# Multi-stage graph neural network ending in masked multi-head neighbour attention

A Trainium2 kernel in Tile, and a series of changes to it. Each change is traced through the code, then its result is given.

The kernel runs its graph stages over 25 blocks of up to 128 nodes, with a padded neighbour count `KS[j]` per block; the function `L23` does a neighbour sum and then multi-head attention. In the attention stage, GpSimd gathers rows of `qvt` into twelve `g3` buffers, four neighbours to a tile, and `score` multiplies them by the block's key row on the Vector engine. After a block's last group a generator, `epil3`, is queued; each step of `tick` advances it to its next `yield`, and it reads the same `g3` tiles a second time, sums the weighted values in PSUM with identity matmuls and hands over to `post3` for the residual block and the scatter. Tile orders all accesses and gives out slots, so the order in which the Python code emits the generator steps decides which slots can come free; the counters `vg` and `vd` keep at most twelve tiles outstanding.

## The kernel

This version passes the check below. Parts that the changes do not touch are left out, as marked.

~~~python
from contextlib import ExitStack
import numpy as np
import concourse.bass as bass
import concourse.tile as tile
from concourse import mybir
from concourse._compat import with_exitstack
F32 = mybir.dt.float32
BF = mybir.dt.bfloat16
I32 = mybir.dt.int32
AF = mybir.ActivationFunctionType
OP = mybir.AluOpType
AX = mybir.AxisListType
PSUM = bass.MemoryType.PSUM
DRAM = bass.MemoryType.DRAM
N = 3125
E = 53125
D = 256
T = 25
KS = [42, 24, 22, 21, 20, 20, 19, 18, 18, 17, 17, 17, 16, 16, 15, 15, 14, 14, 14, 13, 13, 12, 11, 10, 9]
NRS = [128] * 24 + [53]
SO = [sum(KS[:j]) for j in range(T)]
S = sum(KS)
EP, EC = 125, 425
PADF = 48
EPS = 1e-5
KP = [k + 1 for k in KS]
def windows(kp, nr):
    nch = -(-nr * kp // 128)
    win = []
    for c in range(nch):
        n0 = 128 * c // kp
        n1 = min((128 * c + 127) // kp, nr - 1)
        win.append((n0, n1))
    return win
WIN = [windows(KP[j], NRS[j]) for j in range(T)]
NCH = [len(w) for w in WIN]
WID = [max(b - a + 1 for a, b in w) for w in WIN]
CO = [sum(NCH[:j]) for j in range(T)]
SC = sum(NCH)
# ... lines 40 to 44 left out
MTOT = _o
def emask_np():
    m = np.zeros((128, MTOT), np.float32)
    for j in range(T):
        kp, o, w = KP[j], MOFF[(KP[j], NRS[j])], WID[j]
        for c, (n0, n1) in enumerate(WIN[j]):
            for e in range(128):
                n = (128 * c + e) // kp
                if n <= n1:
                    m[e, o + c * w + n - n0] = 1.0
    return m
def extra():
    return {"emask": emask_np()}
ORD3 = [22, 0] + list(range(1, 22)) + [23, 24]
def bc(t, free, off=0, parts=None):
    a = t if isinstance(t, bass.AP) else t[:]
    p = list(a.ap[0])
    if parts is not None:
        p = [p[0], parts]
    return bass.AP(tensor=a.tensor, offset=a.offset + off, ap=[p] + [list(f) for f in free])
class Kern:
    def __init__(self, tc, ins, out, stop=None):
        self.tc, self.nc, self.i, self.out, self.stop = tc, tc.nc, ins, out, stop
        self.done = False
    def gather(self, out, table, idx, axis=0):
        self.nc.gpsimd.indirect_dma_start(
            out=out, out_offset=None, in_=table,
            in_offset=bass.IndirectOffsetOnAxis(ap=idx, axis=axis))
    def run(self):
        with ExitStack() as ctx:
            self.top(ctx)
    def top(self, ctx):
        tc, nc = self.tc, self.nc
        self.cst = ctx.enter_context(tc.tile_pool(name="cst", bufs=1))
        self.dr = ctx.enter_context(tc.tile_pool(name="dr", bufs=1, space=DRAM))
        self.constants()
        self.pos = self.cst.tile([128, S], I32, name="pos_nm")
        self.mask = self.cst.tile([128, S], F32, name="mask_nm")
        self.nperm = self.cst.tile([128, T], I32, name="nperm")
        self.nf = self.cst.tile([128, T], F32, name="nf")
        self.key = self.cst.tile([128, T], F32, name="keyp")
        self.flg = self.cst.tile([128, 2 * T + 5], F32, name="flg")
        nc.vector.memset(self.flg, 0.0)
        self.idxb = self.cst.tile([128, T], I32, name="idxb")
        self.etab = self.dr.tile([(2 * PADF + E) * 3], F32, name="etab")
        self.tabs = [self.dr.tile([T * 128, 257 if l == 0 else 256], F32, name=f"ptab{l}") for l in range(3)]
        self.x1t = self.dr.tile([T * 128, 256], F32, name="x1t")
        self.h1t = self.dr.tile([T * 128, 256], F32, name="h1t")
        self.yt = self.dr.tile([T * 128, 256], F32, name="yt")
        self.qvt = self.dr.tile([T * 128, 512], F32, name="qvt")
        self.kt = self.dr.tile([T * 128, 256], F32, name="kt")
        self.fl = [self.dr.tile([3, 128 * KP[j]], F32, name=f"fl{j}") for j in range(T)]
        self.xpc = ExitStack()
        xpp = self.xpc.enter_context(tc.tile_pool(name="xpp", bufs=1, side="right"))
        self.xp = [xpp.tile([128, D], F32, name=f"xp{j}") for j in range(T)]
        with ExitStack() as c0:
            self.xT = c0.enter_context(tc.tile_pool(name="xTp", bufs=1, side="right")).tile([128, 2, T * 128], F32, name="xT")
            with ExitStack() as c1:
# ... lines 103 to 105 left out
                ep = c0.enter_context(tc.tile_pool(name="em", bufs=1, side="right"))
                self.coef = ep.tile([128, SC, 16], F32, name="coef")
                self.emi = ep.tile([128, SC], I32, name="emi")
# ... lines 109 to 123 left out
        bad = self.cst.tile([1, 1], I32, name="bad")
        with tc.tile_pool(name="fin", bufs=1) as fp, tc.tile_pool(name="finp", bufs=1, space=PSUM) as fpp:
            fs = fp.tile([128, 1], F32, name="fs")
            nc.vector.tensor_reduce(fs, self.flg, AX.X, OP.add)
            ps = fpp.tile([1, 1], F32, name="fps")
# ... lines 129 to 134 left out
    def dump(self, tiles, key):
        if self.stop != key:
            return False
        for j in range(T):
            nr = NRS[j]
            self.scatter(tiles[j][:nr], j)
        self.done = True
        return True
    def scatter(self, src, j):
        nr = NRS[j]
        self.nc.gpsimd.indirect_dma_start(
            out=self.out, out_offset=bass.IndirectOffsetOnAxis(ap=self.nperm[:nr, j:j + 1], axis=0),
            in_=src, in_offset=None)
    def constants(self):
        nc, cst = self.nc, self.cst
        it = cst.tile([128, 128], I32, name="it_pf")
        nc.gpsimd.iota(it, pattern=[[1, 128]], base=0, channel_multiplier=-1)
        self.ident = cst.tile([128, 128], F32, name="ident")
        nc.vector.tensor_scalar(self.ident, it, 0.0, None, OP.is_equal)
        self.uincl = cst.tile([128, 128], F32, name="uincl")
        nc.vector.tensor_scalar(self.uincl, it, 0.0, None, OP.is_ge)
        self.ustr = cst.tile([128, 128], F32, name="ustr")
        nc.vector.tensor_scalar(self.ustr, it, 0.0, None, OP.is_gt)
        self.ltstr = cst.tile([64, 64], F32, name="ltstr")
        nc.vector.tensor_scalar(self.ltstr, it[:64, :64], 0.0, None, OP.is_lt)
        self.sh64 = cst.tile([64, 128], F32, name="sh64")
        nc.vector.tensor_scalar(self.sh64, it[:64, :], 64.0, None, OP.is_equal)
        self.ones = cst.tile([128, 128], F32, name="ones")
        nc.vector.memset(self.ones, 1.0)
        self.ioc = cst.tile([128, 128], F32, name="ioc")
        nc.gpsimd.iota(self.ioc, pattern=[[1, 128]], base=0, channel_multiplier=0,
                       allow_small_or_imprecise_dtypes=True)
        self.iocb = cst.tile([128, 128], BF, name="iocb")
        nc.vector.tensor_copy(self.iocb, self.ioc)
        self.iop = cst.tile([128, 1], F32, name="iop")
        nc.gpsimd.iota(self.iop, pattern=[[0, 1]], base=0, channel_multiplier=1,
                       allow_small_or_imprecise_dtypes=True)
        self.kcb = cst.tile([128, T], F32, name="kcb")
        for j in range(T):
            nc.vector.memset(self.kcb[:, j:j + 1], float((PADF - KS[j] - 1) * 3))
        self.real = cst.tile([128, T], F32, name="real")
        nc.vector.memset(self.real, 1.0)
        nc.vector.tensor_scalar(self.real[:, T - 1:T], self.iop, 53.0, None, OP.is_lt)
    def wL0(self, ctx):
        nc, tc = self.nc, self.tc
        wp = ctx.enter_context(tc.tile_pool(name="w0", bufs=1))
        self.w0 = [wp.tile([128, 2, 512], F32, name=f"w0_{l}") for l in range(3)]
        self.gam = wp.tile([128, 3, 2], F32, name="gam")
        self.bet = wp.tile([128, 3, 2], F32, name="bet")
# ... lines 184 to 186 left out
        with tc.tile_pool(name="w0l", bufs=2) as lp, tc.tile_pool(name="w0p", bufs=2, space=PSUM) as pp:
            for l in range(3):
                th = lp.tile([128, 2, 256], F32, name="th")
                ph = lp.tile([128, 2, 256], F32, name="ph")
# ... lines 191 to 193 left out
                for s, w in enumerate((th, ph)):
                    ps = pp.tile([128, 2, 256], F32, name="wps")
# ... lines 196 to 199 left out
    def pre(self, ctx):
        nc, tc = self.nc, self.tc
        p = ctx.enter_context(tc.tile_pool(name="pre", bufs=1))
        pp = ctx.enter_context(tc.tile_pool(name="prep", bufs=2, space=PSUM))
        p2 = ctx.enter_context(tc.tile_pool(name="prep2", bufs=2, space=PSUM))
        dsti = p.tile([EP, EC + 1], I32, name="dsti")
        nc.vector.memset(dsti[:, EC:EC + 1], -1)
        nc.sync.dma_start(dsti[:, :EC], self.i["dst"].rearrange("(p c) -> p c", p=EP))
        raw = p.tile([EP, 3, EC], I32, name="raw")
# ... lines 209 to 214 left out
        lo_i = p.tile([EP, EC + 1], I32, name="lo_i")
        lob = p.tile([EP, EC + 1], BF, name="lob")
        hib = p.tile([EP, EC + 1], BF, name="hib")
# ... lines 218 to 222 left out
        hp = hctx.enter_context(tc.tile_pool(name="hist", bufs=1))
        ohl = hp.tile([EP, 64, EC + 1], BF, name="ohl")
        ohh = hp.tile([EP, 49, EC + 1], BF, name="ohh")
# ... lines 226 to 229 left out
        tabi = p.tile([EP, EC, 3], F32, name="tabi")
# ... lines 231 to 233 left out
        zt = p.tile([1, PADF * 3], F32, name="zt")
# ... lines 235 to 239 left out
        for c in range(T):
            nr = NRS[c]
            tp = p2.tile([128, 2, 128], F32, name="tp")
# ... lines 243 to 245 left out
        cps = pp.tile([64, 49], F32, name="cps", tag="sm")
        for c in range(EC):
            nc.tensor.matmul(cps, ohl[:, :, c], ohh[:, :, c], start=(c == 0), stop=(c == EC - 1))
        c64 = p.tile([64, 49], F32, name="c64")
        nc.vector.tensor_copy(c64, cps)
        hctx.close()
        pl = ctx.enter_context(tc.tile_pool(name="prel", bufs=1))
        pt = pl.tile([128, T, 257], F32, name="pt")
        for c in range(T):
            nr = NRS[c]
            pq = p2.tile([128, 256], F32, name="pq")
# ... lines 257 to 259 left out
        cp = pp.tile([128, T], F32, name="cp", tag="sm")
        nc.tensor.matmul(cp, self.ident[:64, :], bc(c64, [[2, 25]]), start=True, stop=False)
        nc.tensor.matmul(cp[:, :24], self.sh64, bc(c64, [[2, 24]], off=1), start=False, stop=True)
        cnt = p.tile([128, T], F32, name="cnt")
        nc.vector.tensor_copy(cnt, cp)
        cum = p.tile([128, T], F32, name="cum")
# ... lines 266 to 268 left out
        ep = pp.tile([128, T], F32, name="ep", tag="sm")
        nc.tensor.matmul(ep, self.uincl, cnt, start=True, stop=False)
        nc.tensor.matmul(ep, self.ones, cum, start=False, stop=True)
        epi = p.tile([128, T], I32, name="epi")
        nc.vector.tensor_copy(epi, ep)
        pay = p.tile([128, T, 5], BF, name="pay")
        e0 = p.tile([128, T], I32, name="e0")
# ... lines 276 to 281 left out
        kb = p.tile([128, T], F32, name="kb")
# ... lines 283 to 285 left out
        oh = pl.tile([128, T, 64], BF, name="ohk")
        nc.vector.tensor_tensor(oh, bc(pay, [[5, T], [0, 64]], off=2), bc(self.iocb, [[0, T], [1, 64]]), OP.is_equal)
        ce = p.tile([128, T + 1, 64], BF, name="ce")
# ... lines 289 to 291 left out
        rr = p.tile([128, 64], F32, name="rr")
        nc.vector.tensor_copy(rr, ce[:, T])
        tk = pp.tile([64, 1], F32, name="tk", tag="sm")
        nc.tensor.matmul(tk, rr, self.ones[:, 0:1], start=True, stop=True)
        tb = p.tile([64, 128], F32, name="tb")
        nc.vector.tensor_copy(tb, bc(tk, [[0, 128]]))
        bp = pp.tile([128, 64], F32, name="bp", tag="sm")
        nc.tensor.matmul(bp, self.ustr, rr, start=True, stop=False)
        nc.tensor.matmul(bp, tb, self.ltstr, start=False, stop=True)
        b_s = p.tile([128, 64], F32, name="b_s")
        nc.vector.tensor_copy(b_s, bp)
        w = p.tile([128, T, 64], F32, name="w")
        nc.vector.tensor_tensor(w, ce[:, :T], bc(b_s, [[0, T], [1, 64]]), OP.add)
        nc.vector.tensor_tensor(w, w, oh, OP.mult)
        posf = p.tile([128, T], F32, name="posf")
        nc.vector.tensor_reduce(posf, w, AX.X, OP.add)
        nc.vector.tensor_copy(pt[:, :, 256], posf)
        posi = p.tile([128, T], I32, name="posi")
        nc.vector.tensor_copy(posi, posf)
        pli = p.tile([128, T], I32, name="pli")
        plo = p.tile([128, T], F32, name="plo")
        phb = p.tile([128, T], BF, name="phb")
        nc.vector.tensor_scalar(pli, posi, 127, None, OP.bitwise_and)
        nc.vector.tensor_copy(plo, pli)
        phi_ = p.tile([128, T], I32, name="phi")
        nc.vector.tensor_scalar(phi_, posi, 7, None, OP.arith_shift_right)
        nc.vector.tensor_copy(phb, phi_)
        ohj = p.tile([128, T, T], BF, name="ohj")
        nc.vector.tensor_tensor(ohj, bc(phb, [[1, T], [0, T]]), bc(self.iocb, [[0, T], [1, T]]), OP.is_equal)
        mvp = p.tile([128, T, 5, T], BF, name="mvp")
        nc.vector.tensor_tensor(mvp, bc(ohj, [[T, T], [0, 5], [1, T]]), bc(pay, [[5, T], [1, 5], [0, T]]), OP.mult)
        ohr = p.tile([128, T, 128], BF, name="ohr")
        ip = pp.tile([128, 5, T], F32, name="ip", tag="sm")
# ... lines 325 to 327 left out
        ip_s = p.tile([128, 5, T], F32, name="ip_s")
        nc.vector.tensor_copy(ip_s, ip)
        ef = p.tile([128, T], F32, name="ef")
# ... lines 331 to 339 left out
    def spawn(self, gen):
        self.pend.append(gen)
    def tick(self, n=1, pend=None):
        pend = self.pend if pend is None else pend
        for _ in range(n):
            for g in list(pend):
                try:
                    next(g)
                except StopIteration:
                    pend.remove(g)
    def drain(self):
        while self.pend:
            self.tick()
    def L0(self, ctx):
        nc, tc = self.nc, self.tc
        bp = ctx.enter_context(tc.tile_pool(name="l0b", bufs=3))
        gp = ctx.enter_context(tc.tile_pool(name="l0g", bufs=9))
        wk = ctx.enter_context(tc.tile_pool(name="l0w", bufs=2))
        st = ctx.enter_context(tc.tile_pool(name="l0s", bufs=1))
        pq_ = ctx.enter_context(tc.tile_pool(name="l0pq", bufs=2, space=PSUM))
        tp_ = ctx.enter_context(tc.tile_pool(name="l0tp", bufs=2, space=PSUM))
        pp_ = ctx.enter_context(tc.tile_pool(name="l0pp", bufs=3, space=PSUM))
        ep = ctx.enter_context(tc.tile_pool(name="emp", bufs=2))
        eps_ = ctx.enter_context(tc.tile_pool(name="emps", bufs=1, space=PSUM))
        self.pend = []
        blks, sels, fls = {}, {}, {}
        att = st.tile([16, 16], F32, name="att")
        nc.scalar.dma_start(att[:, :8], self.i["L1_gnn_att1"])
        nc.scalar.dma_start(att[:, 8:], self.i["L1_gnn_att2"])
        is15 = st.tile([16, 1], F32, name="is15")
        nc.vector.tensor_scalar(is15, self.iop[:16], 15.0, None, OP.is_equal)
        def checks():
            f = self.flg
            kc = st.tile([128, T], F32, name="kc")
            nc.vector.scalar_tensor_tensor(kc, self.key, 3.0, self.kcb, OP.mult, OP.add)
            nc.vector.tensor_scalar(f[:, T:2 * T], kc, float(3 * PADF), None, OP.is_gt)
            with tc.tile_pool(name="chk", bufs=1) as cp:
                sd = cp.tile([EP, 3, EC], I32, name="c_sd")
# ... lines 378 to 382 left out
                t = cp.tile([EP, EC], F32, name="c_t")
                nc.vector.tensor_tensor(t, sd[:, 2], sd[:, 1], OP.is_lt)
                nc.vector.tensor_reduce(f[:EP, 2 * T:2 * T + 1], t, AX.X, OP.add)
                a = cp.tile([EP, 2, EC], I32, name="c_a")
                q = cp.tile([EP, 2, EC], I32, name="c_q")
                g = cp.tile([EP, 2, EC], I32, name="c_g")
                w = cp.tile([EP, 2, EC], F32, name="c_w")
                v = t
                r = cp.tile([EP, 4], F32, name="c_r")
                ri = cp.tile([EP, 2, 4], I32, name="c_ri")
                rf = cp.tile([EP, 8], F32, name="c_rf")
# ... lines 394 to 409 left out
                ps = tp_.tile([128, 2, 128], F32, name="tp")
# ... lines 411 to 414 left out
        def fetch(j):
            K, nr = KS[j], NRS[j]
            blk = bp.tile([128, KS[0] + 1, 3], F32, name="blk")
# ... lines 418 to 423 left out
            d = bp.tile([128, KS[0]], F32, name="dsel")
            sel = bp.tile([128, KS[0]], I32, name="sel")
# ... lines 426 to 428 left out
        def fetch2(j):
            K, nr, blk = KS[j], NRS[j], blks[j]
            nc.vector.tensor_tensor(self.flg[:nr, j:j + 1], blk[:nr, K:K + 1, 0], self.nf[:nr, j:j + 1], OP.not_equal)
            fl = bp.tile([128, 3, KP[0]], F32, name="fl")
            if nr < 128:
                nc.vector.memset(fl, 0.0)
            nc.vector.tensor_scalar(fl[:nr, 0, K:K + 1], self.iop[:nr], float(128 * j), None, OP.add)
            nc.vector.tensor_copy(fl[:nr, 1, :K + 1], blk[:nr, :K + 1, 1])
            nc.vector.tensor_tensor(fl[:nr, 2, :K], blk[:nr, :K, 2], self.mask[:nr, SO[j]:SO[j] + K], OP.mult)
            nc.vector.tensor_copy(fl[:nr, 2, K:K + 1], blk[:nr, K:K + 1, 2])
            fls[j] = fl
        def fetch_x(j):
            nr = NRS[j]
            self.gather(self.xp[j][:nr], self.i["x"], self.nperm[:nr, j:j + 1])
            yield
            yield
            tp = tp_.tile([128, 2, 128], F32, name="tp")
            for k in range(2):
                nc.tensor.transpose(tp[:, k, :nr], self.xp[j][:nr, k * 128:(k + 1) * 128], self.ident[:nr, :nr])
            yield
            nc.scalar.copy(self.xT[:, :, j * 128:j * 128 + nr], tp[:, :, :nr])
        def emprep(j):
            kp, nch, nr = KP[j], NCH[j], NRS[j]
            fl = self.fl[j]
            ema = ep.tile([KP[0], 128], F32, name="ema")
# ... lines 454 to 456 left out
            ps = eps_.tile([128, 512], F32, name="emps")
# ... lines 458 to 460 left out
            for c0 in range(0, nch, 8):
                g = min(8, nch - c0)
                et = ep.tile([16, 1024], F32, name="et16")
                ew = ep.tile([16, 1024], F32, name="ew16")
# ... lines 465 to 473 left out
                ps = eps_.tile([128, 512], F32, name="emps")
# ... lines 475 to 477 left out
        def epil(l, j, acc, stat):
            K, nr = KS[j], NRS[j]
            pq = pq_.tile([128, 512], F32, name="pq")
# ... lines 481 to 488 left out
            tp = tp_.tile([128, 2, 128], F32, name="tp")
# ... lines 490 to 495 left out
        def x1gen(j):
            nr = NRS[j]
            tp = tp_.tile([128, 2, 128], F32, name="tp")
            for k in range(2):
                nc.tensor.transpose(tp[:nr, k, :], self.xT[:, k, j * 128:j * 128 + nr], self.ident)
            yield
            u = wk.tile([128, 256], F32, name="ptl", bufs=4)
            nc.vector.tensor_tensor(u[:nr], tp[:nr].rearrange("p a b -> p (a b)"), self.xp[j][:nr], OP.add)
            yield from self.ln(wk, u[:nr], self.xp[j][:nr], nr)
            nc.sync.dma_start(self.x1t[j * 128:j * 128 + nr], self.xp[j][:nr])
            yield
            yield from self.tr(tp_, self.xp[j], self.xT[:, :, j * 128:j * 128 + nr], nr)
        for l in range(3):
            stat = st.tile([128, 2, T, 6], F32, name=f"stat{l}")
# ... lines 510 to 513 left out
            for j in range(T):
# ... lines 515 to 522 left out
                acc = wk.tile([128, 4, 256], F32, name="acc", bufs=3)
                prev = None
                for ci, k0 in enumerate(range(0, K, 4)):
                    g = min(4, K - k0)
                    t = gp.tile([128, 4, 257], F32, name="g")
# ... lines 528 to 548 left out
            mv = st.tile([128, 2, 2], F32, name=f"mv{l}")
            for k in range(2):
                nc.vector.bn_aggr(mv[:, k], stat[:, k].rearrange("p a b -> p (a b)"))
            sc = st.tile([128, 2, 2], F32, name=f"sc{l}")
            ve = st.tile([128, 2], F32, name=f"ve{l}")
# ... lines 554 to 559 left out
            for c0 in range(0, N, 512):
# ... lines 561 to 563 left out
                for j in range(c0 // 128, (c1 + 127) // 128):
                    nr = NRS[j]
                    if l < 2:
                        pq = pp_.tile([128, 256], F32, name="pp")
                        for k in range(2):
                            nc.tensor.matmul(pq[:nr], self.xT[:, k, j * 128:j * 128 + nr], self.w0[l + 1][:, k, :256], start=(k == 0), stop=(k == 1))
                        ptl = wk.tile([128, 256], F32, name="ptl", bufs=4)
# ... lines 571 to 577 left out
    def ln(self, pool, u, out, nr):
        nc = self.nc
        st = pool.tile([128, 6], F32, name="ln_st", bufs=4)
        mv = pool.tile([128, 2], F32, name="ln_mv", bufs=4)
        rs = pool.tile([128, 1], F32, name="ln_rs", bufs=4)
        nc.vector.bn_stats(st[:nr], u)
        nc.vector.bn_aggr(mv[:nr], st[:nr])
        nc.vector.tensor_scalar(rs[:nr], mv[:nr, 1:2], EPS, None, OP.add)
        nc.scalar.activation(rs[:nr], rs[:nr], AF.Sqrt)
        yield
        nc.vector.reciprocal(rs[:nr], rs[:nr])
        nc.vector.tensor_scalar(out, u, mv[:nr, 0:1], rs[:nr], OP.subtract, OP.mult)
    def tr(self, psp, src, dst, nr, name="tp"):
        nc = self.nc
        tp = psp.tile([128, 2, 128], F32, name=name)
        for k in range(2):
            nc.tensor.transpose(tp[:, k, :nr], src[:nr, k * 128:(k + 1) * 128], self.ident[:nr, :nr])
        yield
        nc.scalar.copy(dst, tp[:, :, :nr])
    def lnf(self, *a):
        for _ in self.ln(*a):
            pass
    def bcl(self, pool, name, ap):
        t = pool.tile([128, ap.shape[0]], F32, name=name)
        self.nc.scalar.dma_start(t, ap.partition_broadcast(128))
        return t
    def L1(self, ctx):
        nc, tc = self.nc, self.tc
        wp = ctx.enter_context(tc.tile_pool(name="l1w", bufs=1))
        em = wp.tile([128, MTOT], F32, name="emask")
        nc.scalar.dma_start(em, self.i["emask"])
        basis, root, bias, lg, lb = [], [], [], [], []
        for li in (1, 2):
            b = wp.tile([128, 8, 2, 256], F32, name=f"basis{li}")
            nc.scalar.dma_start(b, self.i[f"L1_gnn_basis{li}"].rearrange("b (k p) o -> p b k o", p=128))
            basis.append(b)
            r = wp.tile([128, 2, 256], F32, name=f"root{li}")
# ... lines 615 to 618 left out
            bi = wp.tile([1, 256], F32, name=f"bias{li}")
# ... lines 620 to 623 left out
        w2 = wp.tile([128, 2, 256], F32, name="w2")
        nc.scalar.dma_start(w2, self.i["L2_gnn_W"].rearrange("(k p) o -> p k o", p=128))
        rc = wp.tile([128, T], F32, name="rc")
        nc.vector.tensor_scalar(rc, self.key, 1.0, None, OP.add)
        self.dinv = self.cst.tile([128, T], F32, name="dinv")
# ... lines 629 to 631 left out
        gp = ctx.enter_context(tc.tile_pool(name="l1g", bufs=24))
        wk = ctx.enter_context(tc.tile_pool(name="l1k", bufs=2))
        zp_ = ctx.enter_context(tc.tile_pool(name="l1z", bufs=2, space=PSUM))
        yp_ = ctx.enter_context(tc.tile_pool(name="l1y", bufs=1, space=PSUM))
        mvw = max(NCH[j] * WID[j] * 8 for j in range(T))
        def epil(li, j, zt, zs, halves):
# ... lines 638 to 640 left out
            y2 = yp_.tile([128, 256], F32, name="y2")
# ... lines 642 to 645 left out
            yp = yp_.tile([128, 256], F32, name="yp")
# ... lines 647 to 652 left out
            t = wk.tile([128, 256], F32, name="t")
            nc.scalar.activation(t[:nr], yp[:nr], AF.Copy, scale=rc[:nr, j:j + 1])
            u = wk.tile([128, 256], F32, name="u")
# ... lines 656 to 659 left out
            if li == 0:
                hh = wk.tile([128, 256], F32, name="hh")
# ... lines 662 to 665 left out
            else:
# ... lines 667 to 669 left out
                xt = wk.tile([128, 2, 128], F32, name="xt")
                yield from self.tr(yp_, self.xp[j], xt[:, :, :nr], nr)
                yw = yp_.tile([128, 256], F32, name="yw")
# ... lines 673 to 675 left out
                hh = wk.tile([128, 256], F32, name="hh")
                nc.scalar.activation(hh[:nr], yw[:nr], AF.Copy, scale=self.dinv[:nr, j:j + 1])
                nc.sync.dma_start(self.yt[j * 128:j * 128 + nr], hh[:nr])
        for li in range(2):
            table = (self.x1t, self.h1t)[li]
            for j in range(T):
                K, kp, nr, nch, wd = KS[j], KP[j], NRS[j], NCH[j], WID[j]
                mv = wk.tile([128, mvw], F32, name="mv")
# ... lines 684 to 689 left out
                zt = [zp_.tile([128, 2, 512], F32, name="z") for _ in halves]
                first = [True, True]
                zs = wk.tile([128, 2, 8, 128], F32, name="zs")
                done = 0
                for c in range(nch):
                    g = gp.tile([128, 256], F32, name="gx")
# ... lines 696 to 715 left out
    def evac(self, zs, zt, halves, q):
        a, b = halves[q]
        for h in range(2):
            self.nc.scalar.copy(zs[:, h, :, a:b], bc(zt[q], [[1, 8], [8, b - a]], off=h * 512))
    def L23(self, ctx):
        nc, tc = self.nc, self.tc
        wp = ctx.enter_context(tc.tile_pool(name="l3w", bufs=1))
        b2 = self.bcl(wp, "b2", self.i["L2_gnn_b"])
        wq = wp.tile([128, 2, 768], F32, name="wq")
        win = wp.tile([128, 2, 1024], F32, name="win")
        wout = wp.tile([128, 8, 256], F32, name="wout")
        bq = wp.tile([1, 768], F32, name="bq")
        bi = wp.tile([128, 8], F32, name="bi")
        bo = wp.tile([1, 256], F32, name="bo")
        gb = wp.tile([128, 4, 2], F32, name="gb")
        wqkv = self.i["L3_gnn_Wqkv"].rearrange("(k p) o -> p k o", p=128)
        bqkv = self.i["L3_gnn_bqkv"].rearrange("(a b) -> a b", a=1)
        for s0, d0 in ((0, 0), (256, 512), (512, 256)):
            nc.scalar.dma_start(wq[:, :, d0:d0 + 256], wqkv[:, :, s0:s0 + 256])
            nc.scalar.dma_start(bq[:, d0:d0 + 256], bqkv[:, s0:s0 + 256])
        nc.scalar.dma_start(win, self.i["L3_gnn_W_in"].rearrange("(k p) o -> p k o", p=128))
        nc.scalar.dma_start(wout, self.i["L3_gnn_W_out"].rearrange("(k p) o -> p k o", p=128))
        nc.scalar.dma_start(bo, self.i["L3_gnn_b_out"].rearrange("(a b) -> a b", a=1))
        with nc.allow_non_contiguous_dma(reason="small"):
            nc.scalar.dma_start(bi, self.i["L3_gnn_b_in"].rearrange("(k p) -> p k", p=128))
            for q, n in enumerate(("ln_attn_g", "ln_attn_b", "ln_res_g", "ln_res_b")):
                nc.scalar.dma_start(gb[:, q], self.i["L3_gnn_" + n].rearrange("(k p) -> p k", p=128))
        with tc.tile_pool(name="l3wp", bufs=1, space=PSUM) as pp:
            ps = pp.tile([1, 768], F32, name="wps")
            for a, b in ((0, 512), (512, 768)):
                for k in range(2):
                    nc.tensor.matmul(ps[:, a:b], gb[:, 1, k:k + 1], wq[:, k, a:b], start=(k == 0), stop=(k == 1))
            nc.vector.tensor_tensor(bq, bq, ps, OP.add)
            nc.vector.tensor_scalar(bq[:, :256], bq[:, :256], 1.0 / 16.0, None, OP.mult)
            ps = pp.tile([128, 8], F32, name="bps")
            for f in range(8):
                for k in range(2):
                    nc.tensor.matmul(ps[:, f:f + 1], win[:, k, f * 128:(f + 1) * 128], gb[:, 3, k:k + 1], start=(k == 0), stop=(k == 1))
            nc.vector.tensor_tensor(bi, bi, ps, OP.add)
            for k in range(2):
                nc.vector.tensor_scalar(wq[:, k, :256], wq[:, k, :256], gb[:, 0, k:k + 1], 1.0 / 16.0, OP.mult, OP.mult)
                nc.vector.tensor_scalar(wq[:, k, 256:], wq[:, k, 256:], gb[:, 0, k:k + 1], None, OP.mult)
                nc.vector.tensor_scalar(win[:, k], win[:, k], gb[:, 2, k:k + 1], None, OP.mult)
        self.pend = []
        with ExitStack() as c1:
            gp = c1.enter_context(tc.tile_pool(name="l2g", bufs=10))
            wk = c1.enter_context(tc.tile_pool(name="l2k", bufs=3))
            pp = c1.enter_context(tc.tile_pool(name="l2p", bufs=2, space=PSUM))
            def epil2(j, acc):
                nr = NRS[j]
                u = wk.tile([128, 256], F32, name="u")
# ... lines 767 to 769 left out
                h = wk.tile([128, 256], F32, name="h")
                yield from self.ln(wk, self.xp[j][:nr], h[:nr], nr)
                yield
                ht = wk.tile([128, 2, 128], F32, name="ht")
                yield from self.tr(pp, h, ht[:, :, :nr], nr)
                qp = pp.tile([128, 768], F32, name="qp")
                for a, b in ((0, 512), (512, 768)):
                    for k in range(2):
                        nc.tensor.matmul(qp[:nr, a:b], ht[:, k, :nr], wq[:, k, a:b], start=(k == 0), stop=False)
                    nc.tensor.matmul(qp[:nr, a:b], self.ones[0:1, :nr], bq[:, a:b], start=False, stop=True)
                yield
                qs = wk.tile([128, 768], F32, name="qs")
                nc.scalar.copy(qs[:nr, :512], qp[:nr, :512])
                nc.scalar.copy(qs[:nr, 512:], qp[:nr, 512:])
                nc.sync.dma_start(self.qvt[j * 128:j * 128 + nr], qs[:nr, :512])
                nc.sync.dma_start(self.kt[j * 128:j * 128 + nr], qs[:nr, 512:])
            for j in range(T):
                K, nr = KS[j], NRS[j]
                acc = wk.tile([128, 256], F32, name="acc", bufs=4)
                nc.sync.dma_start(acc[:nr], self.yt[j * 128:j * 128 + nr])
                nc.vector.tensor_scalar(acc[:nr], acc[:nr], 2.0, None, OP.mult)
                for k0 in range(0, K, 4):
                    g = gp.tile([128, 4, 256], F32, name="g2")
# ... lines 793 to 801 left out
        self.pend2 = []
        self.vd = self.vg = 0
        gp = ctx.enter_context(tc.tile_pool(name="l3g", bufs=12))
        wk = ctx.enter_context(tc.tile_pool(name="l3k", bufs=2))
        pp = ctx.enter_context(tc.tile_pool(name="l3p", bufs=1, space=PSUM))
        def lna(u, out, nr):
            st = wk.tile([128, 6], F32, name="la_st", bufs=4)
            mv = wk.tile([128, 2], F32, name="la_mv", bufs=4)
            rs = wk.tile([128, 2], F32, name="la_rs", bufs=4)
            nc.vector.bn_stats(st[:nr], u)
            nc.vector.bn_aggr(mv[:nr], st[:nr])
            nc.vector.tensor_scalar(rs[:nr, 0:1], mv[:nr, 1:2], EPS, None, OP.add)
            nc.scalar.activation(rs[:nr, 0:1], rs[:nr, 0:1], AF.Sqrt)
            yield
            nc.vector.reciprocal(rs[:nr, 0:1], rs[:nr, 0:1])
            nc.vector.scalar_tensor_tensor(rs[:nr, 1:2], mv[:nr, 0:1], -1.0, rs[:nr, 0:1], OP.mult, OP.mult)
            yield
            nc.scalar.activation(out, u, AF.Identity, bias=rs[:nr, 1:2], scale=rs[:nr, 0:1])
        def score(g, kk, k0, gn, sc, nr):
            pr = wk.tile([128, 4, 256], F32, name="pr", bufs=5)
            nc.vector.tensor_tensor(pr[:nr, :gn], g[:nr, :gn, :256], bc(kk, [[0, gn], [1, 256]], parts=nr), OP.mult)
            nc.vector.tensor_reduce(sc[:nr, k0:k0 + gn], pr[:nr, :gn].rearrange("p g (h d) -> p g h d", d=32), AX.X, OP.add)
        def epil3(j, sc, mb, groups):
            K, nr = KS[j], NRS[j]
            nc.vector.tensor_tensor(sc[:nr, 1:K + 1], sc[:nr, 1:K + 1], bc(mb, [[1, K], [0, 8]], parts=nr), OP.add)
            m = wk.tile([128, 3, 8], F32, name="m", bufs=4)
            nc.vector.tensor_reduce(m[:nr, 0], sc[:nr, :K + 1].rearrange("p k h -> p h k"), AX.X, OP.max)
            nc.vector.tensor_tensor(sc[:nr, :K + 1], sc[:nr, :K + 1], bc(m, [[0, K + 1], [1, 8]], parts=nr), OP.subtract)
            nc.scalar.activation(sc[:nr, :K + 1], sc[:nr, :K + 1], AF.Exp)
            yield
            yield
            nc.vector.tensor_reduce(m[:nr, 1], sc[:nr, :K + 1].rearrange("p k h -> p h k"), AX.X, OP.add)
            nc.vector.reciprocal(m[:nr, 2], m[:nr, 1])
            ap_ = pp.tile([128, 256], F32, name="ap", bufs=2)
            for gi, (g, k0, gn) in enumerate(groups):
                pr = wk.tile([128, 4, 256], F32, name="pr", bufs=5)
                nc.vector.tensor_tensor(pr[:nr, :gn].rearrange("p g (h d) -> p g h d", d=32),
                                        bc(g, [[512, gn], [32, 8], [1, 32]], off=256, parts=nr),
                                        bc(sc, [[8, gn], [1, 8], [0, 32]], off=k0 * 8, parts=nr), OP.mult)
                for k in range(gn):
                    nc.tensor.matmul(ap_[:nr], self.ident[:nr, :nr], pr[:nr, k], start=(k0 + k == 0), stop=(k0 + k == K))
                self.vd += 1
                yield
            self.pend2.append(post3(j, ap_, m))
        def post3(j, ap_, m):
            nr = NRS[j]
            yield
            xx = wk.tile([128, 256], F32, name="xx", bufs=3)
            nc.vector.tensor_tensor(xx[:nr].rearrange("p (h d) -> p h d", d=32), ap_[:nr].rearrange("p (h d) -> p h d", d=32),
                                    bc(m, [[1, 8], [0, 32]], off=16, parts=nr), OP.mult)
            nc.vector.tensor_tensor(xx[:nr], xx[:nr], self.xp[j][:nr], OP.add)
            y = wk.tile([128, 256], F32, name="y", bufs=3)
            yield from lna(xx[:nr], y[:nr], nr)
            yield
            yield
            yt = wk.tile([128, 2, 128], F32, name="yt")
            yield from self.tr(pp, y, yt[:, :, :nr], nr)
            hp = pp.tile([128, 8, 128], F32, name="hp")
            gt = wk.tile([128, 8, 128], F32, name="gt")
            for f in range(8):
                for k in range(2):
                    nc.tensor.matmul(hp[:, f, :nr], win[:, k, f * 128:(f + 1) * 128], yt[:, k, :nr], start=(k == 0), stop=(k == 1))
                if f == 3:
                    yield
            yield
            for f in range(8):
                nc.scalar.activation(gt[:, f, :nr], hp[:, f, :nr], AF.Gelu, bias=bi[:, f:f + 1])
            yield
            op = pp.tile([128, 256], F32, name="op")
            nc.tensor.matmul(op[:nr], self.ones[0:1, :nr], bo, start=True, stop=False)
            nc.tensor.matmul(op[:nr], self.ident[:nr, :nr], self.xp[j][:nr], start=False, stop=False)
            for f in range(8):
                nc.tensor.matmul(op[:nr], gt[:, f, :nr], wout[:, f], start=False, stop=(f == 7))
            yield
            nc.vector.tensor_tensor(xx[:nr], op[:nr], xx[:nr], OP.add)
            fo = wk.tile([128, 256], F32, name="fo")
            yield from lna(xx[:nr], fo[:nr], nr)
            yield
            self.scatter(fo[:nr], j)
        for j in ORD3:
            K, nr = KS[j], NRS[j]
            kk = wk.tile([128, 256], F32, name="kk", bufs=3)
            nc.sync.dma_start(kk[:nr], self.kt[j * 128:j * 128 + nr])
            mb = wk.tile([128, KS[0]], F32, name="mb", bufs=3)
            nc.vector.tensor_scalar(mb[:nr, :K], self.mask[:nr, SO[j]:SO[j] + K], 1e30, -1e30, OP.mult, OP.add)
            sc = wk.tile([128, KP[0], 8], F32, name="sc", bufs=3)
            groups = []
            for k0 in range(0, K + 1, 4):
                gn = min(4, K + 1 - k0)
                while self.vg - self.vd >= 12:
                    self.tick(1)
                self.vg += 1
                g = gp.tile([128, 4, 512], F32, name="g3")
                for k in range(gn):
# ... lines 896 to 899 left out
                    self.gather(g[:nr, k], self.qvt[:N], self.pos[:nr, s:s + 1])
                groups.append((g, k0, gn))
                score(g, kk, k0, gn, sc, nr)
                self.tick(2)
                self.tick(1 if K > 14 else 2, self.pend2)
            self.spawn(epil3(j, sc, mb, groups))
        while self.pend or self.pend2:
            self.tick(2)
            self.tick(1, self.pend2)
    def slow(self, ctx):
        nc, tc = self.nc, self.tc
        P, C = EP, EC
        NT = 25
        big = ctx.enter_context(tc.tile_pool(name="sb", bufs=1))
        edst = big.tile([P, 4, C], I32, name="s_e")
# ... lines 915 to 918 left out
        efl = big.tile([P, 2, C], F32, name="s_f")
        nc.vector.tensor_copy(efl[:, 0], edst[:, 1])
        nc.sync.dma_start(efl[:, 1], self.i["edge_weight"].rearrange("(p c) -> p c", p=P))
        xs = big.tile([P, NT, 256], F32, name="s_x")
        nc.sync.dma_start(xs, self.i["x"].rearrange("(t p) d -> p t d", p=P))
        dr = ctx.enter_context(tc.tile_pool(name="sdr", bufs=1, space=DRAM))
        tab = dr.tile([N, 256], F32, name="s_tab")
        htab = dr.tile([N, 4096], F32, name="s_h")
        qvt = dr.tile([N, 768], F32, name="s_qkv")
        scd = dr.tile([E, 8], F32, name="s_sc")
        mtd = dr.tile([N, 8], F32, name="s_m")
        ps2 = ctx.enter_context(tc.tile_pool(name="sps", bufs=2, space=PSUM))
        sm = ctx.enter_context(tc.tile_pool(name="ssm", bufs=2))
        dinv = big.tile([P, NT], F32, name="s_dinv")
        cnt = big.tile([P, NT], F32, name="s_cnt")
        def trn(src, dst):
            tp = ps2.tile([128, 2, 128], F32, name="s_tp")
            for k in range(2):
                nc.tensor.transpose(tp[:, k, :P], src[:, k * 128:(k + 1) * 128], self.ident[:P, :P])
            nc.scalar.copy(dst, tp[:, :, :P])
        def segsum(acc, width, build):
            with tc.tile_pool(name="sgg", bufs=2) as g, tc.tile_pool(name="sg1", bufs=1) as g1:
                io = g1.tile([P, N], F32, name="s_io")
                nc.gpsimd.iota(io, pattern=[[1, N]], base=0, channel_multiplier=0, allow_small_or_imprecise_dtypes=True)
                nc.vector.memset(acc, 0.0)
                with tc.For_i(0, C, 1) as c:
                    ix = g.tile([P, 4], I32, name="s_ix")
                    nc.vector.tensor_copy(ix.rearrange("p (a b) -> p a b", b=1), edst[:, :, bass.ds(c, 1)])
                    fx = g.tile([P, 2], F32, name="s_fx")
                    nc.vector.tensor_copy(fx.rearrange("p (a b) -> p a b", b=1), efl[:, :, bass.ds(c, 1)])
                    msg = g.tile([P, width], F32, name="s_msg")
                    build(g, c, ix, fx, msg)
                    oh = g.tile([P, N], F32, name="s_oh")
                    nc.vector.tensor_scalar(oh, io, fx[:, 0:1], None, OP.is_equal)
                    for t in range(NT):
                        ps = ps2.tile([P, width], F32, name="s_ps")
                        nc.tensor.matmul(ps, oh[:, t * P:(t + 1) * P], msg, start=True, stop=True)
                        nc.vector.tensor_tensor(acc[:, t], acc[:, t], ps, OP.add)
        with tc.tile_pool(name="sl0", bufs=1) as b0:
            with ExitStack() as c1:
                self.wL0(c1)
                hT = b0.tile([128, 2, N], F32, name="s_hT")
                pT = b0.tile([128, 2, N], F32, name="s_pT")
                qT = b0.tile([128, 2, N], F32, name="s_qT")
                aT = b0.tile([128, 2, N], F32, name="s_aT")
                for t in range(NT):
                    trn(xs[:, t], hT[:, :, t * P:(t + 1) * P])
                for l in range(3):
                    for c0 in range(0, N, 512):
                        c1_ = min(c0 + 512, N)
                        for w, dst in enumerate((pT, qT)):
                            for o in range(2):
                                ps = ps2.tile([128, 512], F32, name="s_ps")
# ... lines 972 to 976 left out
                    with tc.For_i(0, E, P) as i:
                        sd = sm.tile([1, 2, P], I32, name="s_sd")
# ... lines 979 to 986 left out
                    stt = sm.tile([128, 2, 7, 6], F32, name="s_st")
                    mv = sm.tile([128, 2, 2], F32, name="s_mv")
                    sc = sm.tile([128, 3, 2], F32, name="s_sc2")
# ... lines 990 to 1001 left out
            for t in range(NT):
                tp = ps2.tile([128, 2, 128], F32, name="s_tp")
# ... lines 1004 to 1007 left out
        big2 = ctx.enter_context(tc.tile_pool(name="sb2", bufs=1))
        hs = big2.tile([P, NT, 256], F32, name="s_hs")
        acc = big2.tile([P, NT, 264], F32, name="s_acc")
        with tc.tile_pool(name="sl1", bufs=1) as b1:
            nc.vector.tensor_copy(hs, xs)
            for li in (1, 2):
                with tc.tile_pool(name="sl1w", bufs=1) as bw, tc.tile_pool(name="sl1k", bufs=1) as bk:
                    bas = bw.tile([128, 8, 2, 256], F32, name="s_bas")
                    nc.sync.dma_start(bas, self.i[f"L1_gnn_basis{li}"].rearrange("b (k p) o -> p b k o", p=128))
                    attb = bw.tile([128, 128], F32, name="s_att")
                    nc.sync.dma_start(attb, self.i[f"L1_gnn_att{li}"].rearrange("r b -> (r b)").partition_broadcast(128))
                    wr = bw.tile([128, 2, 16, 256], F32, name="s_wr")
# ... lines 1020 to 1023 left out
                    for t in range(NT):
                        ht = bk.tile([128, 2, P], F32, name="s_ht")
                        trn(hs[:, t], ht)
                        ho = bk.tile([P, 4096], F32, name="s_ho")
                        for r in range(0, 16, 2):
                            ps = ps2.tile([128, 512], F32, name="s_ps")
# ... lines 1030 to 1033 left out
                def bm(g, c, ix, fx, msg):
                    gx = g.tile([P, 256], F32, name="s_gx")
                    self.gather(gx, htab.rearrange("n (r d) -> (n r) d", r=16), ix[:, 3:4])
                    nc.vector.tensor_scalar(msg[:, :256], gx, fx[:, 1:2], None, OP.mult)
                    nc.vector.memset(msg[:, 256:257], 1.0)
                segsum(acc[:, :, :257], 257, bm)
                with tc.tile_pool(name="sl1p", bufs=1) as bw, tc.tile_pool(name="sl1q", bufs=2) as bk:
                    root = bw.tile([128, 2, 256], F32, name="s_root")
# ... lines 1042 to 1049 left out
                    for t in range(NT):
                        o15 = bk.tile([P, 256], F32, name="s_o15")
                        nc.sync.dma_start(o15, htab[t * P:(t + 1) * P, 15 * 256:])
                        ht = bk.tile([128, 2, P], F32, name="s_ht")
                        trn(hs[:, t], ht)
                        ps = ps2.tile([128, 512], F32, name="s_ps")
# ... lines 1056 to 1069 left out
        def gather_tab(g, c, ix, fx, msg):
            self.gather(msg, tab[:], ix[:, 0:1])
        with tc.tile_pool(name="sl2", bufs=1) as bw, tc.tile_pool(name="sl2k", bufs=2) as bk:
            w2 = bw.tile([128, 2, 256], F32, name="s_w2")
            nc.sync.dma_start(w2, self.i["L2_gnn_W"].rearrange("(k p) o -> p k o", p=128))
            b2 = self.bcl(bw, "s_b2", self.i["L2_gnn_b"])
            for t in range(NT):
                ht = bk.tile([128, 2, P], F32, name="s_ht")
                trn(xs[:, t], ht)
                ps = ps2.tile([128, 512], F32, name="s_ps")
# ... lines 1080 to 1084 left out
            for t in range(NT):
                u = bk.tile([P, 256], F32, name="s_u")
# ... lines 1087 to 1090 left out
        with tc.tile_pool(name="sl3", bufs=1) as bw, tc.tile_pool(name="sl3k", bufs=2) as bk:
            wq = bw.tile([128, 2, 768], F32, name="s_wq")
# ... lines 1093 to 1096 left out
            for t in range(NT):
                h = bk.tile([P, 256], F32, name="s_u")
# ... lines 1099 to 1101 left out
                ht = bk.tile([128, 2, P], F32, name="s_ht")
                trn(h, ht)
                qk = bk.tile([P, 768], F32, name="s_qk")
                for a, b in ((0, 512), (512, 768)):
                    ps = ps2.tile([128, 512], F32, name="s_ps")
# ... lines 1107 to 1112 left out
            with tc.For_i(0, C, 1) as c:
                ix = sm.tile([P, 2], I32, name="s_ix2")
                nc.vector.tensor_copy(ix.rearrange("p (a b) -> p a b", b=1), edst[:, :2, bass.ds(c, 1)])
                gs = bk.tile([P, 768], F32, name="s_gs")
                gd = bk.tile([P, 768], F32, name="s_gd")
# ... lines 1118 to 1120 left out
                sc = sm.tile([P, 8], F32, name="s_s8")
                nc.vector.tensor_reduce(sc, gs[:, :256].rearrange("p (h d) -> p h d", d=32), AX.X, OP.add)
                nc.sync.dma_start(scv[:, bass.ds(c, 1), :], sc.rearrange("p (a b) -> p a b", a=1))
            with tc.tile_pool(name="s_m1", bufs=1) as mp:
                mt = mp.tile([8, N], F32, name="s_mt")
                nc.vector.memset(mt, -3e38)
                with tc.For_i(0, E, P) as i:
                    sd = sm.tile([1, 2, P], I32, name="s_sd")
                    nc.sync.dma_start(sd[:, 1], self.i["dst"][bass.ds(i, P)].rearrange("(a b) -> a b", a=1))
                    sr = sm.tile([P, 8], F32, name="s_sr")
                    nc.sync.dma_start(sr, scd[bass.ds(i, P), :])
                    tp = ps2.tile([128, 2, 128], F32, name="s_tp")
                    nc.tensor.transpose(tp[:8, 0, :P], sr, self.ident[:P, :P])
                    st = sm.tile([8, P], F32, name="s_sT")
# ... lines 1135 to 1138 left out
                for t in range(NT):
                    tp = ps2.tile([128, 2, 128], F32, name="s_tp")
                    nc.tensor.transpose(tp[:P, 0, :8], mt[:, t * P:(t + 1) * P], self.ident[:8, :8])
                    sr = sm.tile([P, 8], F32, name="s_sr")
                    nc.vector.tensor_copy(sr, tp[:P, 0, :8])
                    nc.sync.dma_start(mtd[t * P:(t + 1) * P], sr)
            def bm3(g, c, ix, fx, msg):
                gx = g.tile([P, 768], F32, name="s_g3")
                self.gather(gx, qvt[:], ix[:, 0:1])
                gm = g.tile([P, 8], F32, name="s_gm")
                self.gather(gm, mtd[:], ix[:, 1:2])
                sc = g.tile([P, 8], F32, name="s_s9")
                nc.sync.dma_start(sc.rearrange("p (a b) -> p a b", a=1), scv[:, bass.ds(c, 1), :])
                nc.vector.tensor_tensor(sc, sc, gm, OP.subtract)
                nc.scalar.activation(msg[:, 256:], sc, AF.Exp)
                nc.vector.tensor_tensor(msg[:, :256].rearrange("p (h d) -> p h d", d=32),
                                        gx[:, 512:].rearrange("p (h d) -> p h d", d=32),
                                        bc(msg, [[1, 8], [0, 32]], off=256), OP.mult)
            segsum(acc, 264, bm3)
        with tc.tile_pool(name="sl4", bufs=1) as bw, tc.tile_pool(name="sl4k", bufs=2) as bk:
# ... lines 1159 to 1161 left out
            win = bw.tile([128, 2, 1024], F32, name="s_win")
            nc.sync.dma_start(win, self.i["L3_gnn_W_in"].rearrange("(k p) o -> p k o", p=128))
            wout = bw.tile([128, 8, 256], F32, name="s_wout")
            nc.sync.dma_start(wout, self.i["L3_gnn_W_out"].rearrange("(k p) o -> p k o", p=128))
            bi = bw.tile([128, 8], F32, name="s_bi")
            with nc.allow_non_contiguous_dma(reason="small"):
                nc.sync.dma_start(bi, self.i["L3_gnn_b_in"].rearrange("(k p) -> p k", p=128))
            for t in range(NT):
                rs = bk.tile([P, 8], F32, name="s_rs")
                nc.vector.tensor_scalar(rs, acc[:, t, 256:], 1e-30, None, OP.max)
                nc.vector.reciprocal(rs, rs)
                xx = bk.tile([P, 256], F32, name="s_xx")
# ... lines 1174 to 1176 left out
                y = bk.tile([P, 256], F32, name="s_y")
# ... lines 1178 to 1182 left out
                yt = bk.tile([128, 2, P], F32, name="s_yt")
                trn(y, yt)
                gt = bk.tile([128, 8, P], F32, name="s_gt")
                for f in range(8):
                    ps = ps2.tile([128, 512], F32, name="s_ps")
# ... lines 1188 to 1190 left out
                ps = ps2.tile([128, 512], F32, name="s_ps")
# ... lines 1192 to 1196 left out
def emit(tc, ins, out, stop=None):
    Kern(tc, ins, out, stop).run()
_INS = ['x', 'src', 'dst', 'edge_type_16', 'edge_weight', 'L0_gnn_thetas', 'L0_gnn_phis', 'L0_gnn_gammas',
# ... lines 1200 to 1203 left out
def kernel(**inputs):
# ... lines 1205 to 1208 left out
    for name in _INS + ["emask"]:
        a = np.ascontiguousarray(inputs[name]) if name != "emask" else emask_np()
        arrays[f"in_{name}_dram"] = a
        args[name] = nc.dram_tensor(f"in_{name}_dram", a.shape, mybir.dt.from_np(a.dtype), kind="ExternalInput").ap()
    out = nc.dram_tensor("out_0_dram", (N, D), F32, kind="ExternalOutput").ap()
# ... lines 1214 to 1218 left out
~~~

## The check

Each version is built for the chip and then run in the instruction-level simulator with its race detector on. The run must end, and the outputs must be finite and agree with the reference within bounds. A version can fail by a data race (a PSUM bank conflict among them), a semaphore race, a deadlock, NaN or inf, wrong values, a read of memory that it has not written, or a refusal by the build. The simulator fills memory that was never written with NaN and refuses most reads of bytes that still belong to an earlier tile. Tile gives a tile its slot at its first write; tiles of one tag take their slots in the order in which the code first writes them, while other ready work may be reordered; a deadlock over slots is found when the kernel is built.

## Change 1, to the kernel above

~~~diff
--- before.py
+++ after.py
@@ -55,7 +55,7 @@
     return m
 def extra():
     return {"emask": emask_np()}
-ORD3 = [22, 0] + list(range(1, 22)) + [23, 24]
+NCOLS = [128] * 24 + [53]
 def bc(t, free, off=0, parts=None):
     a = t if isinstance(t, bass.AP) else t[:]
     p = list(a.ap[0])
@@ -339,14 +339,13 @@
         nc.scalar.dma_start(t0[3072:3125], pt[:53, 24])
     def spawn(self, gen):
         self.pend.append(gen)
-    def tick(self, n=1, pend=None):
-        pend = self.pend if pend is None else pend
+    def tick(self, n=1):
         for _ in range(n):
-            for g in list(pend):
+            for g in list(self.pend):
                 try:
                     next(g)
                 except StopIteration:
-                    pend.remove(g)
+                    self.pend.remove(g)
     def drain(self):
         while self.pend:
             self.tick()
@@ -799,8 +798,6 @@
             self.drain()
             if self.dump(self.xp, "x3"):
                 return
-        self.pend2 = []
-        self.vd = self.vg = 0
         gp = ctx.enter_context(tc.tile_pool(name="l3g", bufs=12))
         wk = ctx.enter_context(tc.tile_pool(name="l3k", bufs=2))
         pp = ctx.enter_context(tc.tile_pool(name="l3p", bufs=1, space=PSUM))
@@ -824,11 +821,10 @@
         def epil3(j, sc, mb, groups):
             K, nr = KS[j], NRS[j]
             nc.vector.tensor_tensor(sc[:nr, 1:K + 1], sc[:nr, 1:K + 1], bc(mb, [[1, K], [0, 8]], parts=nr), OP.add)
-            m = wk.tile([128, 3, 8], F32, name="m", bufs=4)
+            m = wk.tile([128, 3, 8], F32, name="m")
             nc.vector.tensor_reduce(m[:nr, 0], sc[:nr, :K + 1].rearrange("p k h -> p h k"), AX.X, OP.max)
             nc.vector.tensor_tensor(sc[:nr, :K + 1], sc[:nr, :K + 1], bc(m, [[0, K + 1], [1, 8]], parts=nr), OP.subtract)
             nc.scalar.activation(sc[:nr, :K + 1], sc[:nr, :K + 1], AF.Exp)
-            yield
             yield
             nc.vector.tensor_reduce(m[:nr, 1], sc[:nr, :K + 1].rearrange("p k h -> p h k"), AX.X, OP.add)
             nc.vector.reciprocal(m[:nr, 2], m[:nr, 1])
@@ -840,11 +836,8 @@
                                         bc(sc, [[8, gn], [1, 8], [0, 32]], off=k0 * 8, parts=nr), OP.mult)
                 for k in range(gn):
                     nc.tensor.matmul(ap_[:nr], self.ident[:nr, :nr], pr[:nr, k], start=(k0 + k == 0), stop=(k0 + k == K))
-                self.vd += 1
-                yield
-            self.pend2.append(post3(j, ap_, m))
-        def post3(j, ap_, m):
-            nr = NRS[j]
+                if gi % 2 == 1:
+                    yield
             yield
             xx = wk.tile([128, 256], F32, name="xx", bufs=3)
             nc.vector.tensor_tensor(xx[:nr].rearrange("p (h d) -> p h d", d=32), ap_[:nr].rearrange("p (h d) -> p h d", d=32),
@@ -852,7 +845,6 @@
             nc.vector.tensor_tensor(xx[:nr], xx[:nr], self.xp[j][:nr], OP.add)
             y = wk.tile([128, 256], F32, name="y", bufs=3)
             yield from lna(xx[:nr], y[:nr], nr)
-            yield
             yield
             yt = wk.tile([128, 2, 128], F32, name="yt")
             yield from self.tr(pp, y, yt[:, :, :nr], nr)
@@ -878,7 +870,7 @@
             yield from lna(xx[:nr], fo[:nr], nr)
             yield
             self.scatter(fo[:nr], j)
-        for j in ORD3:
+        for j in range(T):
             K, nr = KS[j], NRS[j]
             kk = wk.tile([128, 256], F32, name="kk", bufs=3)
             nc.sync.dma_start(kk[:nr], self.kt[j * 128:j * 128 + nr])
@@ -888,9 +880,6 @@
             groups = []
             for k0 in range(0, K + 1, 4):
                 gn = min(4, K + 1 - k0)
-                while self.vg - self.vd >= 12:
-                    self.tick(1)
-                self.vg += 1
                 g = gp.tile([128, 4, 512], F32, name="g3")
                 for k in range(gn):
                     if k0 + k == 0:
@@ -900,12 +889,9 @@
                     self.gather(g[:nr, k], self.qvt[:N], self.pos[:nr, s:s + 1])
                 groups.append((g, k0, gn))
                 score(g, kk, k0, gn, sc, nr)
-                self.tick(2)
-                self.tick(1 if K > 14 else 2, self.pend2)
+                self.tick(2 if K > 14 else 3)
             self.spawn(epil3(j, sc, mb, groups))
-        while self.pend or self.pend2:
-            self.tick(2)
-            self.tick(1, self.pend2)
+        self.drain()
     def slow(self, ctx):
         nc, tc = self.nc, self.tc
         P, C = EP, EC
~~~

The change merges `post3` into `epil3`, drops `pend2` and the `vg`/`vd` throttle, yields once per two groups, cuts `m` to two buffers, and visits blocks in plain order. Two things are to be checked: whether `epil3` reads each `g3` tile, in `pr` order, before `score` needs its slot among twelve, and whether two `m` buffers cover every `epil3` generator holding one.

Block 0 has `KS[0]` = 42, so 43 rows a node and eleven `g3` tiles. Block 1's first group takes the twelfth slot, and its second group needs the slot of block 0's first tile. Between the two stands `self.tick(2 if K > 14 else 3)`: the first step runs `epil3` to the yield after `AF.Exp`, the second runs `gi` 0 and 1 up to `if gi % 2 == 1`. Both reads, and their `pr` tiles, therefore precede the thirteenth tile's `score` in the code and depend on nothing later. Each further group takes one tile while two steps read up to four. Later blocks have at most seven tiles, all read within three groups of the next block.

`m` is first written in a generator's first step and last read by the multiply into `xx` with `off=16`. With G groups that is step G//2 + 3: step 8 for block 0, at most 6 afterwards. Block 1 gives 7 × 2 = 14 steps and every later block at least 8. One `m` is live at a time, so two buffers cover it.

Verdict: it passes the check.

Result: the version passed the check.

## Change 2, on top of change 1

~~~diff
--- before.py
+++ after.py
@@ -778,8 +778,9 @@
                     nc.tensor.matmul(qp[:nr, a:b], self.ones[0:1, :nr], bq[:, a:b], start=False, stop=True)
                 yield
                 qs = wk.tile([128, 768], F32, name="qs")
-                nc.scalar.copy(qs[:nr, :512], qp[:nr, :512])
-                nc.scalar.copy(qs[:nr, 512:], qp[:nr, 512:])
+                nc.scalar.activation(qs[:nr, :256], qp[:nr, :256], AF.Copy, scale=1.0 / 16.0)
+                nc.scalar.copy(qs[:nr, 256:512], qp[:nr, 512:])
+                nc.scalar.copy(qs[:nr, 512:], qp[:nr, 256:512])
                 nc.sync.dma_start(self.qvt[j * 128:j * 128 + nr], qs[:nr, :512])
                 nc.sync.dma_start(self.kt[j * 128:j * 128 + nr], qs[:nr, 512:])
             for j in range(T):
~~~

The change replaces the two copies from `qp` into `qs` by three, scaling the first 256 columns by 1/16 and exchanging the other two 256-column blocks. Two things are to be checked: whether the column order of `wq` and `bq` makes `qvt` receive query and value and `kt` receive key, and whether the factor 1/16 is applied to the query exactly once.

The loop over `((0, 0), (256, 512), (512, 256))` puts the query columns of `wq` and `bq` at 0, the key at 512 and the value at 256. So `qp` holds query, value, key. Now `qs[:nr, 256:512]` takes `qp[:nr, 512:]`, the key, and `qs[:nr, 512:]` takes `qp[:nr, 256:512]`, the value. `qvt` receives `qs[:nr, :512]`, which is query and key; `kt` receives the value. `score` then multiplies gathered queries by value rows in `kk`, and `epil3`, reading `g` at `off=256`, sums keys instead of values.

The factor is already in the weights: `wq[:, k, :256]` and `bq[:, :256]` are each multiplied by `1.0 / 16.0` before the blocks start. The Trainium skill's page "ScalarE: Activation LUTs" gives an ACTIVATE as func(scale * in + bias), so `AF.Copy` with `scale=1.0 / 16.0` applies it again, making 1/256. Subtracting the maximum in `epil3` removes an offset, not a factor. All slots and orders stay legal; the attention output is finite and wrong.

Verdict: it gives wrong values.

Result: the version gave wrong values.

~~~text
output 0 (3125, 256): relative error 2.742e-01 (under 2e-2 is asked for); farthest at (1448, 65): -0.9507429003715515 for 0.4809204638004303
~~~

## Change 3, on top of change 1

~~~diff
--- before.py
+++ after.py
@@ -55,7 +55,7 @@
     return m
 def extra():
     return {"emask": emask_np()}
-NCOLS = [128] * 24 + [53]
+ORD3 = [22, 0] + list(range(1, 22)) + [23, 24]
 def bc(t, free, off=0, parts=None):
     a = t if isinstance(t, bass.AP) else t[:]
     p = list(a.ap[0])
@@ -821,10 +821,11 @@
         def epil3(j, sc, mb, groups):
             K, nr = KS[j], NRS[j]
             nc.vector.tensor_tensor(sc[:nr, 1:K + 1], sc[:nr, 1:K + 1], bc(mb, [[1, K], [0, 8]], parts=nr), OP.add)
-            m = wk.tile([128, 3, 8], F32, name="m")
+            m = wk.tile([128, 3, 8], F32, name="m", bufs=4)
             nc.vector.tensor_reduce(m[:nr, 0], sc[:nr, :K + 1].rearrange("p k h -> p h k"), AX.X, OP.max)
             nc.vector.tensor_tensor(sc[:nr, :K + 1], sc[:nr, :K + 1], bc(m, [[0, K + 1], [1, 8]], parts=nr), OP.subtract)
             nc.scalar.activation(sc[:nr, :K + 1], sc[:nr, :K + 1], AF.Exp)
+            yield
             yield
             nc.vector.tensor_reduce(m[:nr, 1], sc[:nr, :K + 1].rearrange("p k h -> p h k"), AX.X, OP.add)
             nc.vector.reciprocal(m[:nr, 2], m[:nr, 1])
@@ -839,12 +840,14 @@
                 if gi % 2 == 1:
                     yield
             yield
+            yield
             xx = wk.tile([128, 256], F32, name="xx", bufs=3)
             nc.vector.tensor_tensor(xx[:nr].rearrange("p (h d) -> p h d", d=32), ap_[:nr].rearrange("p (h d) -> p h d", d=32),
                                     bc(m, [[1, 8], [0, 32]], off=16, parts=nr), OP.mult)
             nc.vector.tensor_tensor(xx[:nr], xx[:nr], self.xp[j][:nr], OP.add)
             y = wk.tile([128, 256], F32, name="y", bufs=3)
             yield from lna(xx[:nr], y[:nr], nr)
+            yield
             yield
             yt = wk.tile([128, 2, 128], F32, name="yt")
             yield from self.tr(pp, y, yt[:, :, :nr], nr)
@@ -870,7 +873,7 @@
             yield from lna(xx[:nr], fo[:nr], nr)
             yield
             self.scatter(fo[:nr], j)
-        for j in range(T):
+        for j in ORD3:
             K, nr = KS[j], NRS[j]
             kk = wk.tile([128, 256], F32, name="kk", bufs=3)
             nc.sync.dma_start(kk[:nr], self.kt[j * 128:j * 128 + nr])
~~~

The change restores the `ORD3` block order, gives `m` four buffers, and adds yields in `epil3` after the exponential, after the group loop and after `lna`. Two things are to be checked: whether `epil3` of block 0 reads its first `g3` tile before block 1 needs a thirteenth, and whether `ap`, `xx` and `y` have enough buffers for the generators that overlap.

`ORD3` runs block 22 first, with three `g3` tiles, then block 0 with eleven. Within block 0's first two groups, four steps take block 22's `epil3` past both yields after `AF.Exp` and through its three reads. Block 0 therefore ends with eleven slots held, and block 1's first group takes the twelfth. The `tick` after it makes two steps, since `K` is 24, and both stop at the two yields after `AF.Exp`. Block 1's second group then needs a thirteenth tile, and its `score` is emitted before the third step, which holds the read at `gi` 0.

The gather waits for block 0's first slot; that slot waits for `epil3`'s multiply; its `pr` must be first written after `score`'s `pr`; `score` waits for the gather. The circle is closed with twelve of twelve slots held.

`ap`, `xx` and `y` are not the obstacle. Successive generators reach `xx` at least eight steps apart and `xx` lives twelve, so two of three buffers are used; `ap` and `y` live shorter.

Verdict: it deadlocks.

Result: the version deadlocked.

~~~text
DeadlockException: Deadlock detected!
Tile g3_21263 (needed by I-21266, InstDMACopy from kernel.py::70) is waiting for a slot of tag 'g3' (without tag= or offset=, a tile's tag is its name) of pool 'l3g' (bufs=12); all of that tag's slots are held by g3_20971, g3_20990, g3_21027, g3_21054, g3_21073, g3_21093, g3_21128, g3_21163, g3_21190, g3_21210, g3_21226, g3_21244.
Tile kk_21857 (needed by I-21858, InstDMACopy from kernel.py::879) is waiting for a slot of tag 'kk' (without tag= or offset=, a tile's tag is its name) of pool 'l3k' (bufs=3); all of that tag's slots are held by kk_21239, kk_21436, kk_21650.
[cut]
~~~

## Change 4, on top of change 1

~~~diff
--- before.py
+++ after.py
@@ -719,42 +719,24 @@
     def L23(self, ctx):
         nc, tc = self.nc, self.tc
         wp = ctx.enter_context(tc.tile_pool(name="l3w", bufs=1))
+        wq = wp.tile([128, 2, 768], F32, name="wq")
+        nc.scalar.dma_start(wq, self.i["L3_gnn_Wqkv"].rearrange("(k p) o -> p k o", p=128))
+        bq = wp.tile([1, 768], F32, name="bq")
+        nc.scalar.dma_start(bq, self.i["L3_gnn_bqkv"].rearrange("(a b) -> a b", a=1))
         b2 = self.bcl(wp, "b2", self.i["L2_gnn_b"])
-        wq = wp.tile([128, 2, 768], F32, name="wq")
+        ag = self.bcl(wp, "ag", self.i["L3_gnn_ln_attn_g"])
+        ab = self.bcl(wp, "ab", self.i["L3_gnn_ln_attn_b"])
+        rg = self.bcl(wp, "rg", self.i["L3_gnn_ln_res_g"])
+        rb = self.bcl(wp, "rb", self.i["L3_gnn_ln_res_b"])
         win = wp.tile([128, 2, 1024], F32, name="win")
+        nc.scalar.dma_start(win, self.i["L3_gnn_W_in"].rearrange("(k p) o -> p k o", p=128))
         wout = wp.tile([128, 8, 256], F32, name="wout")
-        bq = wp.tile([1, 768], F32, name="bq")
+        nc.scalar.dma_start(wout, self.i["L3_gnn_W_out"].rearrange("(k p) o -> p k o", p=128))
         bi = wp.tile([128, 8], F32, name="bi")
-        bo = wp.tile([1, 256], F32, name="bo")
-        gb = wp.tile([128, 4, 2], F32, name="gb")
-        wqkv = self.i["L3_gnn_Wqkv"].rearrange("(k p) o -> p k o", p=128)
-        bqkv = self.i["L3_gnn_bqkv"].rearrange("(a b) -> a b", a=1)
-        for s0, d0 in ((0, 0), (256, 512), (512, 256)):
-            nc.scalar.dma_start(wq[:, :, d0:d0 + 256], wqkv[:, :, s0:s0 + 256])
-            nc.scalar.dma_start(bq[:, d0:d0 + 256], bqkv[:, s0:s0 + 256])
-        nc.scalar.dma_start(win, self.i["L3_gnn_W_in"].rearrange("(k p) o -> p k o", p=128))
-        nc.scalar.dma_start(wout, self.i["L3_gnn_W_out"].rearrange("(k p) o -> p k o", p=128))
-        nc.scalar.dma_start(bo, self.i["L3_gnn_b_out"].rearrange("(a b) -> a b", a=1))
         with nc.allow_non_contiguous_dma(reason="small"):
             nc.scalar.dma_start(bi, self.i["L3_gnn_b_in"].rearrange("(k p) -> p k", p=128))
-            for q, n in enumerate(("ln_attn_g", "ln_attn_b", "ln_res_g", "ln_res_b")):
-                nc.scalar.dma_start(gb[:, q], self.i["L3_gnn_" + n].rearrange("(k p) -> p k", p=128))
-        with tc.tile_pool(name="l3wp", bufs=1, space=PSUM) as pp:
-            ps = pp.tile([1, 768], F32, name="wps")
-            for a, b in ((0, 512), (512, 768)):
-                for k in range(2):
-                    nc.tensor.matmul(ps[:, a:b], gb[:, 1, k:k + 1], wq[:, k, a:b], start=(k == 0), stop=(k == 1))
-            nc.vector.tensor_tensor(bq, bq, ps, OP.add)
-            nc.vector.tensor_scalar(bq[:, :256], bq[:, :256], 1.0 / 16.0, None, OP.mult)
-            ps = pp.tile([128, 8], F32, name="bps")
-            for f in range(8):
-                for k in range(2):
-                    nc.tensor.matmul(ps[:, f:f + 1], win[:, k, f * 128:(f + 1) * 128], gb[:, 3, k:k + 1], start=(k == 0), stop=(k == 1))
-            nc.vector.tensor_tensor(bi, bi, ps, OP.add)
-            for k in range(2):
-                nc.vector.tensor_scalar(wq[:, k, :256], wq[:, k, :256], gb[:, 0, k:k + 1], 1.0 / 16.0, OP.mult, OP.mult)
-                nc.vector.tensor_scalar(wq[:, k, 256:], wq[:, k, 256:], gb[:, 0, k:k + 1], None, OP.mult)
-                nc.vector.tensor_scalar(win[:, k], win[:, k], gb[:, 2, k:k + 1], None, OP.mult)
+        bo = wp.tile([1, 256], F32, name="bo")
+        nc.scalar.dma_start(bo, self.i["L3_gnn_b_out"].rearrange("(a b) -> a b", a=1))
         self.pend = []
         with ExitStack() as c1:
             gp = c1.enter_context(tc.tile_pool(name="l2g", bufs=10))
@@ -768,6 +750,8 @@
                 yield from self.ln(wk, u[:nr], self.xp[j][:nr], nr)
                 h = wk.tile([128, 256], F32, name="h")
                 yield from self.ln(wk, self.xp[j][:nr], h[:nr], nr)
+                nc.vector.tensor_tensor(h[:nr], h[:nr], ag[:nr], OP.mult)
+                nc.vector.tensor_tensor(h[:nr], h[:nr], ab[:nr], OP.add)
                 yield
                 ht = wk.tile([128, 2, 128], F32, name="ht")
                 yield from self.tr(pp, h, ht[:, :, :nr], nr)
~~~

The change loads the weights of `L23` unmodified, removes the folding of normalization gains and biases, and applies `ag` and `ab` to `h` in `epil2`. Two things are to be checked: whether the columns of `qp` give `qvt` query scaled by 1/16 and value, and `kt` key, and whether the gain `rg` and bias `rb` take effect before `hp` is computed.

`wq` and `bq` are now loaded whole, so the columns of `qp` follow `L3_gnn_Wqkv`: query, key, value. The copies in `epil2` are unchanged: `qs[:nr, :512]` takes `qp[:nr, :512]` and goes to `qvt`, `qs[:nr, 512:]` goes to `kt`. `qvt` thus holds query and key, and `kt` holds the value. `score` multiplies the gathered query by `kk` from `kt`, which is now the value, and `epil3` weights columns at `off=256`, which are keys. The two lines that scaled `wq[:, k, :256]` and `bq[:, :256]` by `1.0 / 16.0` are deleted, while `score` and the `AF.Exp` call carry no scale, so the exponent is also sixteen times too steep.

`rg` and `rb` are loaded with `bcl`. The path in `epil3` runs from `lna(xx[:nr], y[:nr], nr)` through `yt` to `hp` with `win`, and then to `AF.Gelu` with `bi`; neither name enters it, and the folding into `win` and `bi` is removed. This second fault comes after the attention sum, which is already wrong. The output is finite and wrong.

Verdict: it gives wrong values.

Result: the version gave wrong values.

~~~text
output 0 (3125, 256): relative error 4.447e-01 (under 2e-2 is asked for); farthest at (2543, 202): -1.531728744506836 for 0.7526381611824036
~~~
